# A change to a kernel

A Trainium2 kernel in raw Bass. Each change is traced through the code before it is run; then its result is given, and at the end why.

## The inputs

From the reference program:

~~~python
kernel_name = 'mk_seq_postln_d1_jaxref_r8_5fa99a'
_drawn_inputs = setup_inputs
def setup_inputs(seed: int=0):
    np.random.seed(seed)
    _w = jnp.asarray
    def _L0_attn_setup():
        import jax, jax.numpy as jnp
        import numpy as np
        from jax import lax
        D_MODEL, D_STATE, D_CONV, EXPAND = (128, 16, 4, 2)
        D_INNER = EXPAND * D_MODEL
        B, L = (2, 256)
        key = jax.random.key(seed)
        ks = jax.random.split(key, 8)
        s_in = 1.0 / np.sqrt(D_MODEL)
        s_xp = 1.0 / np.sqrt(D_INNER)
        x = jax.random.normal(ks[0], (B, L, D_MODEL), dtype=jnp.float32)
        W_in = jax.random.uniform(ks[1], (2 * D_INNER, D_MODEL), minval=-s_in, maxval=s_in)
        conv_w = jax.random.uniform(ks[2], (D_INNER, 1, D_CONV), minval=-0.5, maxval=0.5)
        conv_b = jax.random.uniform(ks[3], (D_INNER,), minval=-0.5, maxval=0.5)
        W_xproj = jax.random.uniform(ks[4], (1 + 2 * D_STATE, D_INNER), minval=-s_xp, maxval=s_xp)
        W_dt = jax.random.uniform(ks[5], (D_INNER, 1), minval=-1.0, maxval=1.0)
        b_dt = jax.random.uniform(ks[6], (D_INNER,), minval=-1.0, maxval=1.0)
        A_log = jnp.log(jnp.broadcast_to(jnp.arange(1, D_STATE + 1, dtype=jnp.float32), (D_INNER, D_STATE)))
        D = jnp.ones((D_INNER,), dtype=jnp.float32)
        W_out = jax.random.uniform(ks[7], (D_MODEL, D_INNER), minval=-s_xp, maxval=s_xp)
        return {'x': x, 'W_in': W_in, 'conv_w': conv_w, 'conv_b': conv_b, 'W_xproj': W_xproj, 'W_dt': W_dt, 'b_dt': b_dt, 'A_log': A_log, 'D': D, 'W_out': W_out}
    _L0_attn_in = _L0_attn_setup()
    def _L0_ffn_setup():
        import jax, jax.numpy as jnp
        import numpy as np
        D_MODEL = 128
        HIDDEN = 512
        N_EXPERTS = 8
        TOP_K = 2
        key = jax.random.key(seed)
        k_x, k_r, k_w1, k_w2 = jax.random.split(key, 4)
        x = jax.random.normal(k_x, (2, 128, D_MODEL), dtype=jnp.float32)
        Wr = jax.random.normal(k_r, (D_MODEL, N_EXPERTS), dtype=jnp.float32) * 0.02
        W1 = jax.random.normal(k_w1, (N_EXPERTS, D_MODEL, HIDDEN), dtype=jnp.float32) * 0.02
        W2 = jax.random.normal(k_w2, (N_EXPERTS, HIDDEN, D_MODEL), dtype=jnp.float32) * 0.02
        return {'x': x, 'Wr': Wr, 'W1': W1, 'W2': W2}
    _L0_ffn_in = _L0_ffn_setup()
    _d = {'L0_attn_x': _L0_attn_in['x'], 'L0_attn_W_in': _L0_attn_in['W_in'], 'L0_attn_conv_w': _L0_attn_in['conv_w'], 'L0_attn_conv_b': _L0_attn_in['conv_b'], 'L0_attn_W_xproj': _L0_attn_in['W_xproj'], 'L0_attn_W_dt': _L0_attn_in['W_dt'], 'L0_attn_b_dt': _L0_attn_in['b_dt'], 'L0_attn_A_log': _L0_attn_in['A_log'], 'L0_attn_D': _L0_attn_in['D'], 'L0_attn_W_out': _L0_attn_in['W_out'], 'L0_ffn_Wr': _L0_ffn_in['Wr'], 'L0_ffn_W1': _L0_ffn_in['W1'], 'L0_ffn_W2': _L0_ffn_in['W2']}
    _x0 = _d['L0_attn_x']
    _d['L0_attn_x'] = jax.random.normal(jax.random.fold_in(jax.random.key(seed), 1), (8, 512, 128), dtype=_x0.dtype)
    del _x0
    return _d
def setup_inputs(seed=0):
    import zlib
    import numpy as np
    out = dict(_drawn_inputs(seed))
    spreads = {'L0_attn_D': (1.0, 0.6)}
    factors = {'L0_attn_W_xproj': 8.0, 'L0_attn_W_dt': 8.0, 'L0_attn_b_dt': 8.0, 'L0_attn_A_log': 8.0}
    for name, (base, spread) in spreads.items():
        noise = np.random.default_rng([zlib.crc32(name.encode()), seed]).standard_normal(out[name].shape)
        drawn = base * np.exp(spread * noise) if base else spread * noise
        out[name] = jnp.asarray(drawn.astype(out[name].dtype))
    for name, factor in factors.items():
        out[name] = (out[name] * factor).astype(out[name].dtype)
    return out
~~~

## The kernel

This version passes the check below. Parts that the changes do not touch are left out, as marked.

~~~python
import concourse.bass as bass
from concourse import mybir
from contextlib import ExitStack
F32 = mybir.dt.float32
BF16 = mybir.dt.bfloat16
ALU = mybir.AluOpType
ACT = mybir.ActivationFunctionType
P = 128
B, L, DM = 8, 512, 128
DI, NS, KC = 256, 16, 4
NH = DI // P
TT = L // P
NT = B * TT
EPS = 1e-5
NE, HID = 8, 512
HC = HID // P
RING = 8
NSL = -(-(NT + NE - 1) // RING) * RING
YLAG = 5
BLEAD = 2
PE_CONV0 = 11
PE_CONV1 = 0
PE_DT = 4
PE_BC = 5
PE_OUT = 10
PE_Z0 = 7
PE_Z1 = 10
ACT_Z1 = 11
ACT_CONV0 = 15
ACT_CONV1 = 5
ACT_SILUZ = 5
ACT_DT = 8
ACT_EXP = 8
ACT_BC = 8
ACT_SQ = 9
ACT_SQ3 = 10
ACT_MID = 12
ACT_NORM = 3
ACT_Z0 = 11
DVE_GATE = 3
DVE_LOG = 7
DVE_DELTA = 11
DVE_REST = 8
DVE_LOW = 11
DVE_RES = 11
DVE_STAT = 12
DVE_SHIFT = 15
POOL_NORM = 12
POOL_U = 11
TURN = 24
LAST_CHOOSE = 6
LAST_RANK = 7
LAST_OUT = 7
LAST_RES = 8
LAST_STAT = 8
LAST_SHIFT = 10
LAST_NORM = 8
STAGE = 4
XW = DM + 2
NTOK = NT * P
GT = 4
NG = NT // GT
PARTS = ((0, (B - 2) * TT), ((B - 2) * TT, NT))
EG = PARTS[0][1] // GT
LOG_PQ = [(1.0093576036046876, 1.1060657414085027), (-0.08225355201896584, 3.257478545131043),
          (-1.42473938465796, 2.7021118179052617), (-2.321691391327299, 0.43240818485899907)]
LOG_C = 0.005232626352594947
class Batch:
    def __init__(self, pair, base):
        self.pair, self.base = pair, base
        self.n = 2 * pair + base
        self.turn = pair + base // 2
        self.par = base % 2
        self.first = isinstance(pair, int) and self.n == 0
        self.before_last = isinstance(pair, int) and self.n == B - 2
        self.has_two_before = not (isinstance(pair, int) and self.n < 2)
        self.has_two_more = not (isinstance(pair, int) and self.n > B - 3)
    def step(self, d):
        return Batch(self.pair, self.base + d)
    def unit(self, s):
        return self.n * NS + s
class Tile:
    def __init__(self, ring, base):
        self.n = RING * ring + base
        self.const = isinstance(self.n, int)
        self.k, self.turn = base % RING, ring + base // RING
        self.s = base % STAGE
        self.sturn = RING // STAGE * ring + base // STAGE
def wait(eng, sem, value):
    if isinstance(value, int) and value <= 0:
        return
    eng.wait_ge(sem, value)
def build(nc, x, xT, winN, winzT, conv_w, conv_b, wxT, w_dt, b_dt, a_log, d_skip, woutT, wr, w1, w2, out):
    ctx = ExitStack()
    with ctx:
        def sb(name, shape, dt=F32):
            return ctx.enter_context(nc.sbuf_tensor(name, shape, dt))
        def pb(name, shape, dt=F32):
            return ctx.enter_context(nc.psum_tensor(name, shape, dt))
        def sem(name):
            return ctx.enter_context(nc.semaphore(name))
# ... lines 102 to 109 left out
        A = sb("A", [P, NH, NS])
# ... lines 111 to 147 left out
        csb = sb("csb", [P, NB4, L])
        x1 = sb("x1", [P, NT, XW])
        w1_sb = hs[:, :, :, :].rearrange("p b h t -> p (b h t)")
        w2_sb = hc[:, :, :, :].rearrange("p b h t -> p (b h t)")
        hid = da[:, 0:2, :, :].rearrange("p b h t -> p (b h) t")
        hidT = da[:, 2:4, :, :].rearrange("p b h t -> p (b h) t")
        room = sq[:, :, :, :].rearrange("p a h t -> p (a h t)")
        rows_at, turned_at, res_at = 0, RING * XW, RING * XW + STAGE * P
        xs_sb = room[:, rows_at:turned_at].rearrange("p (i c) -> p i c", c=XW)
        xsT = room[:, turned_at:res_at].rearrange("p (i c) -> p i c", c=P)
        res = room[:, res_at:res_at + STAGE * DM].rearrange("p (i c) -> p i c", c=DM)
        xflat = x1[:, :, :].rearrange("p t c -> p (t c)")
        xTs = x1[:, :, :].rearrange("p (b t) c -> p b (t c)", b=B)
        XS = TT * XW
        wr_sb = sb("wr_sb", [P, NE])
        zero = sb("zero", [P, XW])
        tri = sb("tri", [P, P], BF16)
        ones = sb("ones", [P, P], BF16)
        x1T = sb("x1T", [P, 2, GT * P])
        key8 = sb("key8", [P, NT, NE])
        lgt = sb("lgt", [P, NT, NE])
        m1 = sb("m1", [P, NT])
        m2 = sb("m2", [P, NT])
        kmax = sb("kmax", [P, NT])
        key = sb("key", [P, NT, NE])
        hot = sb("hot", [P, NT, NE])
        hotb = [sb(f"hotb{i}", [P, NE, b - a], BF16) for i, (a, b) in enumerate(PARTS)]
        restl = sb("restl", [P, NT, NE])
        carry = [sb(f"carry{i}", [P, NE, b - a]) for i, (a, b) in enumerate(PARTS)]
        upto = [sb(f"upto{i}", [P, NE, b - a]) for i, (a, b) in enumerate(PARTS)]
# ... lines 178 to 180 left out
        ends = sb("ends", [P, 2, NE])
        first_rows = sb("first_rows", [P, NE])
        room_rows = sb("room_rows", [P, NE])
        after = sb("after", [P, NE])
        jump = sb("jump", [P, NE])
        over = sb("over", [P, NE, PARTS[1][1] - PARTS[1][0]])
        start = sb("start", [P, NE])
        slotf = sb("slotf", [P, NT])
        slot = sb("slot", [P, NT], mybir.dt.uint32)
        tno = sb("tno", [1, NSL, 2 * NE])
        past = sb("past", [1, NSL, 2 * NE])
        share = sb("share", [1, NSL, 2 * NE])
        expf = sb("expf", [1, NSL])
        exps = sb("exps", [1, NSL], mybir.dt.int32)
        wtop = sb("wtop", [P, NT])
        st2 = sb("st2", [P, STAGE, 6])
        mv2 = sb("mv2", [P, STAGE, 2])
        ve2 = sb("ve2", [P, STAGE])
        rs2 = sb("rs2", [P, STAGE])
        num = sb("num", [P, STAGE], mybir.dt.uint32)
        toki = sb("toki", [P, NT], mybir.dt.int32)
        ones_f = sb("ones_f", [P, NE])
        trif = sb("trif", [P, P])
        iot = sb("iot", [P, NT, NE], mybir.dt.int32)
        tnoi = sb("tnoi", [1, NSL, 2 * NE], mybir.dt.int32)
        c_d = nc.dram_tensor("C_rows", (2, NS, L), F32, kind="Internal").ap()
        xs_d = nc.dram_tensor("sorted_tokens", (NSL * P, XW), F32, kind="Internal").ap()
        BU = [pb(f"BU{i}", [P, NH, L]) for i in range(2)]
        CB = pb("CB", [P, L])
        b_bank = lambda s: BU[s % NB4 // 2][:, s % 2, :]
        Y = pb("Y", [P, NH, L])
        PJ = pb("PJ", [P, L])
        s_wc = sem("conv_weights_in")
        s_w = sem("weights_in")
        s_id = sem("ident_made")
        s_pick = sem("pick_made")
        s_shift = sem("shifts_ready")
        s_rows = sem("rows_made")
        s_diag = sem("diag_made")
# ... lines 220 to 259 left out
        s_x1 = sem("x1_ready")
        s_out = [sem(f"stored{i}") for i in range(STAGE)]
        s_we = sem("expert_weights_in")
        s_zc = sem("zero_cleared")
        s_zs = sem("zero_made")
        s_zf = sem("sorted_tokens_cleared")
        s_carry = sem("carry_ones")
        s_lgt = sem("logits_copied")
# ... lines 268 to 280 left out
        s_sc = sem("tokens_sorted")
        s_xs = [sem(f"sorted_tile_in{i}") for i in range(RING)]
        s_tx = sem("sorted_tile_transposed")
        s_txc = sem("sorted_tile_copied")
# ... lines 285 to 296 left out
        block = ctx.enter_context(nc.Block())
        def sequences(eng, body, last):
            body(Batch(0, 0))
            body(Batch(0, 1))
            with eng.Fori(1, B // 2 - 1) as pair:
                body(Batch(pair, 0))
                body(Batch(pair, 1))
            body(Batch(0, B - 2))
            last(Batch(0, B - 1))
        def sorted_tiles(eng, step):
            for i in range(RING):
                step(lambda d, i=i: Tile(0, i + d))
            with eng.Fori(1, NSL // RING - 1) as ring:
                for i in range(RING):
                    step(lambda d, i=i: Tile(ring, i + d))
            for i in range(RING):
                step(lambda d, i=i: Tile(NSL // RING - 1, i + d))
        @block.sync
        def _(sp):
            for dst, src in ((cw[:, :, :], conv_w), (win_nat[:, :, :], winN)):
                sp.dma_start(dst, src).then_inc(s_wc, 16)
            sp.dma_start(xTs[:, 0, KC - 1:KC - 1 + L], xT[:, 0, :]).then_inc(s_xT[0], 16)
            for dst, src in ((cb[:, :], conv_b), (wx[:, :, :], wxT), (wdt[:, :], w_dt), (bdt[:, :], b_dt),
                             (alog[:, :, :], a_log), (winz[:, :], winzT), (dsk[:, :], d_skip),
                             (wout[:, :, :], woutT), (wr_sb[:, :], wr)):
                sp.dma_start(dst, src).then_inc(s_w, 16)
            sp.dma_start(xTs[:, 1:, KC - 1:KC - 1 + L], xT[:, 1:, :]).then_inc(s_xT[1], 16)
            sp.wait_ge(s_zs, 1)
            sp.dma_start(xs_d.rearrange("(j p) c -> p j c", p=P),
                         zero[:, :].unsqueeze(1).to_broadcast([P, NSL, XW])).then_inc(s_zf, 16)
            def load_tokens(b):
                sp.dma_start(xtok[:, b.par, :, :], x[:, bass.ds(b.n * TT, TT), :]).then_inc(s_xt[b.par], 16)
            def c_out(b):
                sp.wait_ge(s_cr, b.n + 1)
                sp.dma_start(c_d[b.par], crow[NS:2 * NS, b.par, :]).then_inc(s_cd, 16)
            def spread_c(b, s):
                if s == 0:
                    sp.wait_ge(s_cd, 16 * (b.n + 1))
                if s % 2 == 1:
                    wait(sp, s_hc, b.unit(s) - NB4 + 2)
                sp.dma_start(csb[:, s % NB4, :],
                             c_d[b.par, s:s + 1, :].to_broadcast([P, L])).then_inc(s_C[s % NB4], 16)
            load_tokens(Batch(0, 0))
            c_out(Batch(0, 0))
            def body(b):
                for s in range(NS):
                    if s == 12 and not b.first:
                        sp.wait_ge(s_oa, b.n)
                    spread_c(b, s)
                    if s == 12:
                        load_tokens(b.step(1))
                    if s == 14:
                        c_out(b.step(1))
            def last_body(b):
                for s in range(NS):
                    spread_c(b, s)
            sequences(sp, body, last_body)
            sp.wait_ge(s_hc, B * NS)
            sp.dma_start(w1_sb.rearrange("p (e h) -> p e h", e=NE), w1).then_inc(s_we, 16)
            sp.wait_ge(s_y, B * NS * NH)
            sp.dma_start(w2_sb.rearrange("p (e k c) -> p e k c", e=NE, k=HC), w2).then_inc(s_we, 16)
            def load_tile(j):
                wait(sp, s_r2, j.n - RING + 1)
                wait(sp, s_num, j.n - RING + 1)
                sp.dma_start(xs_sb[:, j.k, :], xs_d[bass.ds(j.n * P, P), :]).then_inc(s_xs[j.k], 16)
            sp.wait_ge(s_sc, 16 * NT)
            for j in range(RING):
                load_tile(Tile(0, j))
            def step(tile):
                j = tile(RING)
                if not j.const or j.n < NSL:
                    load_tile(j)
            sorted_tiles(sp, step)
        @block.tensor
        def _(pe):
            pe.wait_ge(s_wc, 32)
            for h in range(NH):
                pe.wait_ge(s_diag, (h + 1) * KC)
                for k in range(KC):
                    last = nc.tensor.matmul((PJ, CB)[h][:, k * P:(k + 1) * P], win_nat[:, h, :], diagw[:, h, k, :],
                                            start=True, stop=True)
                last.then_inc(s_wcp, 1)
            pe.wait_ge(s_prep, 1)
            def conv(b, h, taps=range(KC), bank=PJ):
                if 0 in taps:
                    if b.first:
                        pe.wait_ge(s_wcc, h + 1)
                    if h == 0:
                        if b.first:
                            pe.wait_ge(s_xT[0], 16)
                        elif isinstance(b.n, int) and b.n == 1:
                            pe.wait_ge(s_xT[1], 16)
                        wait(pe, s_zr, 2 * b.n)
                    elif not b.first:
                        pe.wait_ge(s_cx, 2 * b.n + 1)
                for k in taps:
                    last = nc.tensor.matmul(bank[:, :], wconv[:, h, k, :], xflat[:, bass.ds(b.n * XS + k, L)],
                                            start=(k == 0), stop=(k == KC - 1))
                if KC - 1 in taps:
                    last.then_inc(s_conv, 1)
            def dt(b):
                pe.wait_ge(s_xc, b.n + 1)
                for h in range(NH):
                    last = nc.tensor.matmul(PJ[:, :], wdtb[:, h, :], xc[:, b.par, h, :],
                                            start=(h == 0), stop=(h == NH - 1))
                last.then_inc(s_dt, 1)
            def bc(b):
                pe.wait_ge(s_xc, b.n + 1)
                wait(pe, s_rest, b.n)
                wait(pe, s_cr, b.n)
                wait(pe, s_oa, b.n - 2)
                for h in range(NH):
                    last = nc.tensor.matmul(CB[0:96, :], wbc[:, h, :, :].rearrange("p a s -> p (a s)"),
                                            xc[:, b.par, h, :], start=(h == 0), stop=(h == NH - 1))
                last.then_inc(s_bc, 1)
            def z(b, h):
                if h == 0:
                    pe.wait_ge(s_dtu, 4 * (b.n + 1))
                else:
                    pe.wait_ge(s_zr, 2 * b.n + 1)
                nc.tensor.matmul(PJ[:, :], winz[:, h * P:(h + 1) * P], xflat[:, bass.ds(b.n * XS + KC - 1, L)],
                                 start=True, stop=True).then_inc(s_z, 1)
            def out_proj(b, bank, tiles=range(TT)):
                if 0 in tiles:
                    pe.wait_ge(s_yg, b.n + 1)
                for j in tiles:
                    for h in range(NH):
                        last = nc.tensor.matmul(bank[:, j * P:(j + 1) * P], yg[:, h, j * P:(j + 1) * P],
                                                wout[:, h, :], start=(h == 0), stop=(h == NH - 1))
                if TT - 1 in tiles:
                    last.then_inc(s_o, 1)
            def spread_b(b, s):
                if s == 0:
                    pe.wait_ge(s_lo, b.n + 1)
                wait(pe, s_ub, b.unit(s) - NB4 + 1)
                nc.tensor.matmul(b_bank(s), pick[:, s, :], parts[:, b.par, :],
                                 start=True, stop=True).then_inc(s_B, 1)
# ... lines 434 to 440 left out
            first = Batch(0, 0)
            conv(first, 0)
            conv(first, 1, bank=BU[0][:, 0, :])
            pe.wait_ge(s_prep, 3)
            pe.wait_ge(s_w, 144)
            dt(first)
            bc(first)
            pe.wait_ge(s_prep, 5)
            z(first, 0)
            pe.wait_ge(s_pick, 1)
            for s in range(BLEAD):
                spread_b(first, s)
            z(first, 1)
            conv(first.step(1), 0)
            def half_slot(b, s, h, more):
                if h == 0 and s + BLEAD < NS:
                    spread_b(b, s + BLEAD)
                elif h == 0 and more:
                    spread_b(b.step(1), s + BLEAD - NS)
                if s >= YLAG:
                    y_sum(b, s - YLAG, h)
                elif not b.first:
                    y_sum(b.step(-1), s - YLAG + NS, h)
            def early_routing(step):
                g, stage = divmod(step, 3)
                if 0 <= g < EG and stage == 0:
                    if g == 0:
                        pe.wait_ge(s_zr, 2 * B)
                    turn_tokens(g, PJ)
                if 0 <= g < EG and stage == 2:
                    if g == 0:
                        pe.wait_ge(s_oa, B - 2)
                    logits(g)
            def body(b):
                nb = b.step(1)
                for s in range(NS):
                    for h in range(NH):
                        half_slot(b, s, h, True)
                        if b.before_last:
                            early_routing(2 * s + h - TURN)
                        if s in (PE_CONV1, PE_CONV1 + 1):
                            conv(nb, 1, [2 * (s - PE_CONV1) + h])
                        if s in (PE_CONV0, PE_CONV0 + 1) and b.has_two_more:
                            conv(b.step(2), 0, [2 * (s - PE_CONV0) + h])
                        if s == PE_DT and h == 1:
                            dt(nb)
                        if s == PE_BC and h == 1:
                            bc(nb)
                        if s in (PE_OUT, PE_OUT + 1) and not b.first:
                            if s == PE_OUT and h == 0:
                                pe.wait_ge(s_rest, b.n + 2)
                                pe.wait_ge(s_cr, b.n + 2)
                            out_proj(b.step(-1), CB, [2 * (s - PE_OUT) + h])
                        if s == PE_Z0 and h == 1:
                            z(nb, 0)
                        if s == PE_Z1 and h == 1:
                            z(nb, 1)
            def last_body(b):
                for s in range(NS):
                    for h in range(NH):
                        half_slot(b, s, h, False)
                        if s in (LAST_OUT, LAST_OUT + 1):
                            if s == LAST_OUT and h == 0:
                                pe.wait_ge(s_lgt, 1)
                            out_proj(b.step(-1), CB, [2 * (s - LAST_OUT) + h])
                        early_routing(2 * (NS + s) + h - TURN)
                        if s == LAST_RANK and h == 1:
                            ranks(0, PJ)
                for s in range(NS - YLAG, NS):
                    for h in range(NH):
                        y_sum(b, s, h)
                pe.wait_ge(s_ub, B * NS)
                pe.wait_ge(s_oa, B - 1)
                turn_tokens(EG, BU[0][:, 0, :])
                pe.wait_ge(s_slot, 1)
                out_proj(b, PJ)
                logits(EG)
# ... lines 518 to 542 left out
            def tile_in(j):
                pe.wait_ge(s_xs[j.k], 16 * (j.turn + 1))
                wait(pe, s_txc, j.n)
                nc.tensor.transpose(CB[:, 0:P], xs_sb[:, j.k, 0:DM], ident[:, :]).then_inc(s_tx, 1)
            def expert(j):
                return pe.value_load(exps[0:1, bass.ds(j.n, 1)], min_val=0, max_val=NE - 1)
# ... lines 549 to 570 left out
            def step(tile):
                j = tile(0)
                if not j.const or j.n + 2 < NSL:
                    tile_in(tile(2))
                if not j.const or j.n + 1 < NSL:
                    up(tile(1))
                turn_hidden(j)
                if not j.const or j.n >= 1:
                    down(tile(-1))
# ... lines 580 to 587 left out
        def _(act):
# ... lines 589 to 597 left out
            def copy_conv(b, h, bank=PJ):
                act.wait_ge(s_conv, 2 * b.n + h + 1)
                nc.scalar.activation(cx[:, h, :], bank[:, :], ACT.Identity, bias=cb[:, h:h + 1]).then_inc(s_cx, 1)
            def silu_x(b):
                act.wait_ge(s_cx, 2 * b.n + 2)
                wait(act, s_y, ((b.n - 2) * NS + 1) * NH)
                nc.scalar.activation(xc[:, b.par, :, :], cx[:, :, :], ACT.Silu).then_inc(s_xc, 1)
            def silu_z(b):
                act.wait_ge(s_zr, 2 * b.n + 2)
                wait(act, s_yg, b.n - 1)
                nc.scalar.activation(sz[:, b.par, :, :], zraw[:, :, :], ACT.Silu).then_inc(s_sz, 1)
            def softplus_in(b):
                act.wait_ge(s_dt, b.n + 1)
                wait(act, s_dl, b.n)
                for h in range(NH):
                    nc.scalar.activation(ex[:, h, :], PJ[:, :], ACT.Abs, scale=wdt[:, h:h + 1],
                                         bias=bdt[:, h:h + 1]).then_inc(s_dtu, 1)
                    nc.scalar.activation(relu[:, h, :], PJ[:, :], ACT.Relu, scale=wdt[:, h:h + 1],
                                         bias=bdt[:, h:h + 1]).then_inc(s_dtu, 1)
            def softplus_exp(b):
                act.wait_ge(s_dtu, 4 * (b.n + 1))
                nc.scalar.activation(ex[:, :, :], ex[:, :, :], ACT.Exp, scale=-1.0).then_inc(s_e, 1)
            def square(b, i):
                act.wait_ge(s_e, b.n + 1)
                nc.scalar.activation(sq[:, i, :, :], ex[:, :, :], ACT.Square, bias=logp[:, i:i + 1]).then_inc(s_sq, 1)
            def bc_high(b):
                act.wait_ge(s_bc, b.n + 1)
                wait(act, s_B, (b.n - 1) * NS)
                nc.scalar.copy(parts[:, b.par, :], CB[0:96, :]).then_inc(s_hi, 1)
            def bc_mid(b):
                act.wait_ge(s_rest, b.n + 1)
                nc.scalar.copy(parts[32:64, b.par, :], rest[32:64, :]).then_inc(s_mid, 1)
                wait(act, s_lo, b.n)
                nc.scalar.copy(mid[64:96, :], rest[64:96, :]).then_inc(s_mid, 1)
            def copy_z(b, h):
                act.wait_ge(s_z, 2 * b.n + h + 1)
                wait(act, s_sz, b.n)
                nc.scalar.copy(zraw[:, h, :], PJ[:, :]).then_inc(s_zr, 1)
            def decay(b, s):
                n = b.unit(s)
                if s == 0:
                    act.wait_ge(s_dl, b.n + 1)
                wait(act, s_h, n - NB4 + 1)
                for h in range(NH):
                    nc.scalar.activation(da[:, s % NB4, h, 1:], delta[:, b.par, h, 1:], ACT.Exp,
                                         scale=A[:, h, s:s + 1]).then_inc(s_a, 1)
            def c_rows(b):
                act.wait_ge(s_bc, b.n + 1)
                for i in range(NB4):
                    wait(act, s_C[i], 16 * (NS // NB4) * (b.n - 1))
                nc.scalar.copy(crow[:, b.par, :], CB[0:2 * NS, :]).then_inc(s_cr, 1)
            def normalize(b):
                act.wait_ge(s_shift, b.n + 1)
                for j in range(TT):
                    nc.scalar.activation(x1[:, bass.ds(b.n * TT + j, 1), 0:DM].rearrange("p a c -> p (a c)"),
                                         rs[:, j, :], ACT.Identity, bias=shifts[:, j:j + 1],
                                         scale=rstd[:, j:j + 1]).then_inc(s_x1, 1)
# ... lines 655 to 660 left out
            square(first, 0)
            bc_high(first)
            c_rows(first)
            square(first, 1)
            square(first, 2)
            bc_mid(first)
            square(first, 3)
            copy_z(first, 0)
            def body(b):
                nb = b.step(1)
                for s in range(NS):
                    decay(b, s)
                    if s == ACT_CONV1:
                        copy_conv(nb, 1)
                        silu_x(nb)
                    if s == ACT_SILUZ:
                        silu_z(b)
                    if s == ACT_DT:
                        softplus_in(nb)
                    if s == ACT_EXP:
                        softplus_exp(nb)
                        square(nb, 0)
                    if s == ACT_BC:
                        bc_high(nb)
                        c_rows(nb)
                    if s == ACT_SQ:
                        square(nb, 1)
                        square(nb, 2)
                    if s == ACT_SQ3:
                        square(nb, 3)
                    if s == ACT_MID:
                        bc_mid(nb)
                    if s == ACT_NORM and b.has_two_before:
                        normalize(b.step(-2))
                    if b.first and s == 1:
                        copy_z(b, 1)
                    if b.first and s == 2:
                        copy_conv(nb, 0)
                    if s == ACT_Z0:
                        copy_z(nb, 0)
                    if s == ACT_Z1:
                        copy_z(nb, 1)
                    if b.before_last:
                        early_copies(s)
                    if s == ACT_CONV0 and b.has_two_more:
                        copy_conv(b.step(2), 0)
            def early_copies(unit):
                for g in range(EG):
                    if unit == (TURN + 3 * g) // 2 + 2:
                        copy_turned(g, PJ)
            def copy_turned(g, bank):
                act.wait_ge(s_xTp, g + 1)
                wait(act, s_lo8, g - 1)
                nc.scalar.copy(x1T[:, g % 2, :], bank[:, :]).then_inc(s_xTc, 1)
            def exp_difference(part):
                a, e = PARTS[part]
                act.wait_ge(s_dd, part + 1)
                nc.scalar.activation(wtop[:, a:e], m2[:, a:e], ACT.Exp).then_inc(s_ed, 1)
            def last_body(b):
                for s in range(NS):
                    decay(b, s)
                    if s == ACT_SILUZ:
                        silu_z(b)
                    if s == ACT_NORM:
                        normalize(b.step(-2))
                    early_copies(NS + s)
                    if s == NS - 1:
                        exp_difference(0)
                normalize(b.step(-1))
# ... lines 730 to 734 left out
            def copy_tile(j):
                act.wait_ge(s_tx, j.n + 1)
                wait(act, s_m1, j.n - STAGE + 1)
                nc.scalar.copy(xsT[:, j.s, :], CB[:, 0:P]).then_inc(s_txc, 1)
            def gelu(j):
                act.wait_ge(s_m1, j.n + 1)
                wait(act, s_th, j.n - STAGE + 1)
                nc.scalar.activation(hid[:, j.s, :], BU[0][:, j.k % 2, :], ACT.Gelu).then_inc(s_ge, 1)
            def step(tile):
                j = tile(0)
                if not j.const or j.n + 2 < NSL:
                    copy_tile(tile(2))
                if not j.const or j.n + 1 < NSL:
                    gelu(tile(1))
            copy_tile(Tile(0, 0))
            copy_tile(Tile(0, 1))
            gelu(Tile(0, 0))
            sorted_tiles(act, step)
        @block.vector
        def _(dve):
# ... lines 755 to 767 left out
            last.then_inc(s_prep, 1)
            nc.vector.tensor_copy(wdtb[:, :, :], wx[:, :, 0:1].to_broadcast([P, NH, P])).then_inc(s_prep, 1)
            for h in range(NH):
                nc.vector.tensor_scalar(diagd[:, h, :], ident[:, :], dsk[:, h:h + 1], None, ALU.mult).then_inc(s_prep, 1)
            dve.wait_ge(s_rows, 5)
            nc.vector.tensor_copy(pick[:, :, :], rows[0:96, 0:NS].unsqueeze(2).to_broadcast([96, NS, P])).then_inc(s_pick, 1)
            dve.wait_ge(s_iot, 5)
            nc.vector.memset(ones[:, :], 1.0).then_inc(s_tri, 1)
# ... lines 776 to 787 left out
            def bc_rest(b):
                dve.wait_ge(s_hi, b.n + 1)
                dve.wait_ge(s_cr, b.n + 1)
                wait(dve, s_mid, 2 * b.n)
                nc.vector.tensor_tensor(rest[:, :], CB[0:96, :], parts[:, b.par, :], ALU.subtract).then_inc(s_rest, 1)
            def bc_low(b):
                dve.wait_ge(s_mid, 2 * b.n + 2)
                nc.vector.tensor_tensor(parts[64:96, b.par, :], rest[64:96, :], mid[64:96, :],
                                        ALU.subtract).then_inc(s_lo, 1)
            def log_step(b, i):
                dve.wait_ge(s_sq, 4 * b.n + i + 1)
                if i:
                    dve.wait_ge(s_lg, 4 * b.n + i)
                before = ex[:, :, :] if i == 0 else sq[:, i - 1, :, :]
                nc.vector.scalar_tensor_tensor(sq[:, i, :, :], sq[:, i, :, :], LOG_PQ[i][1], before,
                                               ALU.add, ALU.mult).then_inc(s_lg, 1)
            def make_delta(b):
                dve.wait_ge(s_lg, 4 * b.n + 4)
                wait(dve, s_a, (b.n - 1) * NS * NH)
                nc.vector.scalar_tensor_tensor(delta[:, b.par, :, :], sq[:, 3, :, :], LOG_C, relu[:, :, :],
                                               ALU.mult, ALU.add).then_inc(s_dl, 1)
            def make_ub(b, s):
# ... lines 810 to 813 left out
                wait(dve, s_hc, n - NB4 + 1)
                nc.vector.tensor_tensor(hs[:, s % NB4, :, :], b_bank(s).unsqueeze(1).to_broadcast([P, NH, L]),
                                        u[:, b.par, :, :], ALU.mult).then_inc(s_ub, 1)
            def scan(b, s):
# ... lines 818 to 823 left out
            def unit(b, s, more):
                if s + 1 < NS:
                    make_ub(b, s + 1)
                elif more:
                    make_ub(b.step(1), 0)
                scan(b, s)
            def gate(b):
                dve.wait_ge(s_y, (b.n + 1) * NS * NH)
                dve.wait_ge(s_sz, b.n + 1)
                wait(dve, s_o, b.n)
                nc.vector.tensor_tensor(yg[:, :, :], Y[:, :, :], sz[:, b.par, :, :], ALU.mult).then_inc(s_yg, 1)
            def add_residual(b, bank=CB):
                dve.wait_ge(s_o, b.n + 1)
                dve.wait_ge(s_xt[b.par], 16 * (b.turn + 1))
                wait(dve, s_x1, TT * b.n)
                nc.vector.tensor_tensor(rs[:, :, :].rearrange("p j c -> p (j c)"), bank[:, :],
                                        xtok[:, b.par, :, :].rearrange("p j c -> p (j c)"),
                                        ALU.add).then_inc(s_oa, 1)
# ... lines 842 to 859 left out
            first = Batch(0, 0)
            log_step(first, 0)
            bc_rest(first)
            log_step(first, 1)
            log_step(first, 2)
            bc_low(first)
            log_step(first, 3)
            make_delta(first)
            dve.wait_ge(s_dl, 1)
            nc.vector.tensor_tensor(u[:, 0, :, :], delta[:, 0, :, :], xc[:, 0, :, :], ALU.mult).then_inc(s_u, 1)
            make_ub(first, 0)
            def body(b):
                nb = b.step(1)
                post = not b.first
                for s in range(NS):
                    unit(b, s, True)
                    if s == DVE_GATE and post:
                        gate(b.step(-1))
                    if DVE_LOG <= s < DVE_LOG + 4:
                        log_step(nb, s - DVE_LOG)
                    if s == DVE_REST:
                        bc_rest(nb)
                    if s == DVE_LOW:
                        bc_low(nb)
                    if s == DVE_DELTA:
                        make_delta(nb)
                    if s == DVE_RES and post:
                        add_residual(b.step(-1))
                    if s == DVE_STAT and post:
                        stats(b.step(-1))
                        mean_var(b.step(-1))
                    if s == DVE_SHIFT and post:
                        shift(b.step(-1))
            steps = [0]
            def link(ins):
                steps[0] += 1
                ins.then_inc(s_rt, 1)
                dve.wait_ge(s_rt, steps[0])
            AX = mybir.AxisListType.X
            def token_numbers():
                dve.wait_ge(s_z, 2 * B)
                nc.vector.tensor_copy(x1[:, :, DM + 1:DM + 2], toki[:, :].unsqueeze(2)).then_inc(s_tok, 1)
            def choose(part):
                a, e = PARTS[part]
                n = e - a
                def per_tile(v):
                    return v.unsqueeze(2).to_broadcast([P, n, NE])
                lg, k, ht = lgt[:, a:e, :], key[:, a:e, :], hot[:, a:e, :]
                dve.wait_ge(s_lo8, e // GT)
# ... lines 909 to 920 left out
            def weigh(part):
                a, e = PARTS[part]
                dve.wait_ge(s_ed, part + 1)
                link(nc.vector.tensor_scalar(wtop[:, a:e], wtop[:, a:e], 1.0, None, ALU.add))
                nc.vector.reciprocal(x1[:, a:e, DM:DM + 1], wtop[:, a:e].unsqueeze(2)).then_inc(s_wt, 1)
            def count(part, bank):
                n = NE * (PARTS[part][1] - PARTS[part][0])
# ... lines 928 to 943 left out
            def full_tiles():
                link(nc.vector.tensor_single_scalar(cnti[:, :], cnti[:, :], 7, ALU.logical_shift_right))
            def place_early():
# ... lines 947 to 955 left out
                link(nc.vector.tensor_tensor(pos[0][:, :, :], pos[0][:, :, :],
                                             first_rows[:, :].unsqueeze(2).to_broadcast([P, NE, n]), ALU.add))
                to_slots(0)
            def place_late():
                n = PARTS[1][1] - PARTS[1][0]
                last_early = upto[0][:, :, PARTS[0][1] - PARTS[0][0] - 1]
                def per_expert(v):
                    return v.unsqueeze(2).to_broadcast([P, NE, n])
# ... lines 964 to 986 left out
            def last_body(b):
                for s in range(NS):
                    unit(b, s, False)
                    if s == 1:
                        token_numbers()
                    if s == LAST_CHOOSE:
                        choose(0)
                    if s == NS - 1:
                        weigh(0)
                    if s == DVE_GATE:
                        gate(b.step(-1))
                    if s == LAST_RES:
                        add_residual(b.step(-1))
                    if s == LAST_STAT:
                        stats(b.step(-1))
                        mean_var(b.step(-1))
                    if s == LAST_SHIFT:
                        shift(b.step(-1))
                place_early()
                gate(b)
                add_residual(b, PJ)
                stats(b)
                mean_var(b)
                shift(b)
# ... lines 1011 to 1015 left out
            def copy_hidden(j):
                dve.wait_ge(s_th, j.n + 1)
                wait(dve, s_m2, j.n - STAGE + 1)
                nc.vector.tensor_copy(hidT[:, j.s, :], BU[1][:, j.k % 2, :]).then_inc(s_thc, 1)
            def add_expert(j):
                dve.wait_ge(s_m2, j.n + 1)
                wait(dve, s_out[j.s], 16 * j.sturn)
                nc.vector.scalar_tensor_tensor(res[:, j.s, :], Y[:, j.k % 2, 0:DM], xs_sb[:, j.k, DM:DM + 1],
                                               xs_sb[:, j.k, 0:DM], ALU.mult, ALU.add).then_inc(s_r2, 1)
# ... lines 1025 to 1030 left out
            def variance2(j):
                dve.wait_ge(s_mv2, j.n + 1)
                wait(dve, s_pw, j.n - STAGE + 1)
                nc.vector.tensor_scalar(ve2[:, j.s:j.s + 1], mv2[:, j.s, 1:2], EPS, None, ALU.add).then_inc(s_ve2, 1)
            def final_norm(j):
# ... lines 1036 to 1038 left out
            def step(tile):
                j = tile(0)
                if not j.const or j.n + 1 < NSL:
                    copy_hidden(tile(1))
                add_expert(j)
                if not j.const or j.n >= 2:
                    final_norm(tile(-2))
                stats2(j)
                variance2(j)
            copy_hidden(Tile(0, 0))
            sorted_tiles(dve, step)
            final_norm(Tile(0, NSL - 2))
            final_norm(Tile(0, NSL - 1))
        @block.gpsimd
        def _(pool):
            nc.gpsimd.memset(ident[:, :], 0.0).then_inc(s_id, 1)
            pool.wait_ge(s_id, 1)
            nc.gpsimd.affine_select(out=ident[:, :], in_=ident[:, :], compare_op=ALU.not_equal, fill=1.0, base=0,
                                    pattern=[[-1, P]], channel_multiplier=1).then_inc(s_id, 1)
            nc.gpsimd.memset(half_neg[:, :], -0.5).then_inc(s_rows, 1)
            nc.gpsimd.memset(rows[:, :], 0.0).then_inc(s_rows, 1)
            for i in range(3):
                pool.wait_ge(s_rows, i + 2)
                nc.gpsimd.affine_select(out=rows[:, :], in_=rows[:, :], compare_op=ALU.not_equal, fill=1.0,
                                        base=-2 * NS * i, pattern=[[-1, 2 * NS]],
                                        channel_multiplier=1).then_inc(s_rows, 1)
            nc.gpsimd.memset(zero[:, :], 0.0).then_inc(s_zc, 1)
            pool.wait_ge(s_zc, 1)
            nc.gpsimd.memset(zero[:, DM + 1:DM + 2], float(NTOK)).then_inc(s_zs, 1)
            nc.gpsimd.iota(iot[:, :, :], pattern=[[0, NT], [-1, NE]], base=NE, channel_multiplier=0).then_inc(s_iot, 1)
            nc.gpsimd.memset(trif[:, :], 1.0).then_inc(s_iot, 1)
            pool.wait_ge(s_iot, 2)
            nc.gpsimd.affine_select(out=trif[:, :], in_=trif[:, :], compare_op=ALU.is_gt, fill=0.0, base=0,
                                    pattern=[[1, P]], channel_multiplier=-1).then_inc(s_iot, 1)
            pool.wait_ge(s_iot, 3)
            nc.gpsimd.iota(tnoi[:, :, :], pattern=[[1, NSL], [0, 2 * NE]], base=0, channel_multiplier=0).then_inc(s_iot, 1)
            nc.gpsimd.iota(toki[:, :], pattern=[[P, NT]], base=0, channel_multiplier=1).then_inc(s_iot, 1)
            pool.wait_ge(s_iot, 5)
            def times_c(b, s):
                n = b.unit(s)
                pool.wait_ge(s_h, n + 1)
                pool.wait_ge(s_C[s % NB4], 16 * (NS // NB4 * b.n + s // NB4 + 1))
                wait(pool, s_y, NH * (n - NB4 + 1))
                nc.gpsimd.tensor_tensor(hc[:, s % NB4, :, :], hs[:, s % NB4, :, :],
                                        csb[:, s % NB4, :].unsqueeze(1).to_broadcast([P, NH, L]),
                                        ALU.mult).then_inc(s_hc, 1)
            def make_u(b):
                pool.wait_ge(s_dl, b.n + 1)
                wait(pool, s_ub, NS * (b.n - 1))
                nc.gpsimd.tensor_tensor(u[:, b.par, :, :], delta[:, b.par, :, :], xc[:, b.par, :, :],
                                        ALU.mult).then_inc(s_u, 1)
            def norm(b):
                wait(pool, s_x1, TT * b.n)
                pool.wait_ge(s_ve, 2 * b.n + 2)
                nc.gpsimd.tensor_tensor(rstd[:, :], vare[:, :], half_neg[:, :], ALU.pow).then_inc(s_rstd, 1)
            def body(b):
                post = not b.first
                for s in range(NS):
                    times_c(b, s)
                    if s == POOL_U:
                        make_u(b.step(1))
                    if s == POOL_NORM and post:
                        norm(b.step(-1))
            def last_body(b):
                for s in range(NS):
                    times_c(b, s)
                    if s == LAST_NORM:
                        norm(b.step(-1))
                pool.wait_ge(s_tok, 1)
                pool.wait_ge(s_zf, 16)
                pool.wait_ge(s_slot, 1)
                pool.wait_ge(s_wt, 1)
                pool.wait_ge(s_x1, PARTS[0][1])
                for t in range(*PARTS[0]):
                    if t == POOL_LAST_NORM:
                        norm(b)
                    rows_out(t)
                pool.wait_ge(s_slot, 2)
                pool.wait_ge(s_wt, 2)
                pool.wait_ge(s_x1, NT)
                for t in range(*PARTS[1]):
                    rows_out(t)
            def rows_out(t):
                nc.gpsimd.indirect_dma_start(xs_d, bass.IndirectOffsetOnAxis(ap=slot[:, t:t + 1], axis=0),
                                             x1[:, t, :], None).then_inc(s_sc, 16)
            POOL_LAST_NORM = 8
            sequences(pool, body, last_body)
            def scatter(n):
                pool.wait_ge(s_fin, n + 1)
                pool.wait_ge(s_num, n + 1)
                nc.gpsimd.indirect_dma_start(out, bass.IndirectOffsetOnAxis(ap=num[:, n % STAGE:n % STAGE + 1], axis=0),
                                             res[:, n % STAGE, :], None, bounds_check=NTOK - 1,
                                             oob_is_err=False).then_inc(s_out[n % STAGE], 16)
            for n in range(NSL):
                if n >= 2:
                    scatter(n - 2)
                pool.wait_ge(s_ve2, n + 1)
                wait(pool, s_fin, n - STAGE + 1)
                nc.gpsimd.tensor_tensor(rs2[:, n % STAGE:n % STAGE + 1], ve2[:, n % STAGE:n % STAGE + 1],
                                        half_neg[:, 0:1], ALU.pow).then_inc(s_pw, 1)
            scatter(NSL - 2)
            scatter(NSL - 1)
            for k in range(STAGE):
                pool.wait_ge(s_out[k], 16 * NSL // STAGE)
def kernel(**inputs):
    import numpy as np
    import concourse.bacc as bacc
    from concourse.bass_utils import run_bass_kernel_spmd
    nc = bacc.Bacc("TRN2", target_bir_lowering=False, num_devices=1)
    w = {k[3:]: np.asarray(v) for k, v in inputs.items()}
    halves = lambda a: np.ascontiguousarray(a.reshape(NH, P, -1).transpose(1, 0, 2))
    x = w["attn_x"].reshape(B * TT, P, DM)
    arrays = {
        "x": np.ascontiguousarray(x.transpose(1, 0, 2)),
        "xT": np.ascontiguousarray(w["attn_x"].transpose(2, 0, 1)),
        "winN": halves(w["attn_W_in"][:DI]),
# ... lines 1155 to 1167 left out
    args = [nc.dram_tensor(f"in_{k}", v.shape, mybir.dt.from_np(v.dtype), kind="ExternalInput").ap()
            for k, v in arrays.items()]
    out = nc.dram_tensor("out_dram", (NTOK, DM), F32, kind="ExternalOutput").ap()
# ... lines 1171 to 1174 left out
~~~

## The check

Each version is built for the chip and then run in the instruction-level simulator with its race detector on. The run must end, and the outputs must be finite and agree with the reference within bounds. A version can fail by a data race, a semaphore race, a deadlock, NaN or inf, wrong values, a read of memory that it has not written, or a refusal by the build. The simulator fills memory that was never written with NaN and refuses most reads of bytes that still belong to an earlier tile.

## Change 1, to the kernel above

~~~diff
--- before.py
+++ after.py
@@ -15,7 +15,8 @@
 NE, HID = 8, 512
 HC = HID // P
 RING = 8
-NSL = -(-(NT + NE - 1) // RING) * RING
+NSL = NT + NE - 1
+RINGS = -(-NSL // RING)
 YLAG = 5
 BLEAD = 2
 PE_CONV0 = 11
@@ -47,6 +48,7 @@
 DVE_SHIFT = 15
 POOL_NORM = 12
 POOL_U = 11
+LATE = 1
 TURN = 24
 LAST_CHOOSE = 6
 LAST_RANK = 7
@@ -72,6 +74,7 @@
         self.turn = pair + base // 2
         self.par = base % 2
         self.first = isinstance(pair, int) and self.n == 0
+        self.late = LATE if self.first else 0
         self.before_last = isinstance(pair, int) and self.n == B - 2
         self.has_two_before = not (isinstance(pair, int) and self.n < 2)
         self.has_two_more = not (isinstance(pair, int) and self.n > B - 3)
@@ -204,7 +207,7 @@
         iot = sb("iot", [P, NT, NE], mybir.dt.int32)
         tnoi = sb("tnoi", [1, NSL, 2 * NE], mybir.dt.int32)
         c_d = nc.dram_tensor("C_rows", (2, NS, L), F32, kind="Internal").ap()
-        xs_d = nc.dram_tensor("sorted_tokens", (NSL * P, XW), F32, kind="Internal").ap()
+        xs_d = nc.dram_tensor("sorted_tokens", (RINGS * RING * P, XW), F32, kind="Internal").ap()
         BU = [pb(f"BU{i}", [P, NH, L]) for i in range(2)]
         CB = pb("CB", [P, L])
         b_bank = lambda s: BU[s % NB4 // 2][:, s % 2, :]
@@ -306,11 +309,11 @@
         def sorted_tiles(eng, step):
             for i in range(RING):
                 step(lambda d, i=i: Tile(0, i + d))
-            with eng.Fori(1, NSL // RING - 1) as ring:
+            with eng.Fori(1, RINGS - 1) as ring:
                 for i in range(RING):
                     step(lambda d, i=i: Tile(ring, i + d))
-            for i in range(RING):
-                step(lambda d, i=i: Tile(NSL // RING - 1, i + d))
+            for i in range(NSL - RING * (RINGS - 1)):
+                step(lambda d, i=i: Tile(RINGS - 1, i + d))
         @block.sync
         def _(sp):
             for dst, src in ((cw[:, :, :], conv_w), (win_nat[:, :, :], winN)):
@@ -323,7 +326,7 @@
             sp.dma_start(xTs[:, 1:, KC - 1:KC - 1 + L], xT[:, 1:, :]).then_inc(s_xT[1], 16)
             sp.wait_ge(s_zs, 1)
             sp.dma_start(xs_d.rearrange("(j p) c -> p j c", p=P),
-                         zero[:, :].unsqueeze(1).to_broadcast([P, NSL, XW])).then_inc(s_zf, 16)
+                         zero[:, :].unsqueeze(1).to_broadcast([P, RINGS * RING, XW])).then_inc(s_zf, 16)
             def load_tokens(b):
                 sp.dma_start(xtok[:, b.par, :, :], x[:, bass.ds(b.n * TT, TT), :]).then_inc(s_xt[b.par], 16)
             def c_out(b):
@@ -450,8 +453,6 @@
             pe.wait_ge(s_pick, 1)
             for s in range(BLEAD):
                 spread_b(first, s)
-            z(first, 1)
-            conv(first.step(1), 0)
             def half_slot(b, s, h, more):
                 if h == 0 and s + BLEAD < NS:
                     spread_b(b, s + BLEAD)
@@ -478,22 +479,27 @@
                         half_slot(b, s, h, True)
                         if b.before_last:
                             early_routing(2 * s + h - TURN)
-                        if s in (PE_CONV1, PE_CONV1 + 1):
-                            conv(nb, 1, [2 * (s - PE_CONV1) + h])
-                        if s in (PE_CONV0, PE_CONV0 + 1) and b.has_two_more:
-                            conv(b.step(2), 0, [2 * (s - PE_CONV0) + h])
-                        if s == PE_DT and h == 1:
+                        k = s - b.late
+                        if b.first and s == 0 and h == 1:
+                            z(b, 1)
+                        if b.first and s == 1:
+                            conv(nb, 0, [2 * h, 2 * h + 1])
+                        if k - b.late in (PE_CONV1, PE_CONV1 + 1):
+                            conv(nb, 1, [2 * (k - b.late - PE_CONV1) + h])
+                        if k in (PE_CONV0, PE_CONV0 + 1) and b.has_two_more:
+                            conv(b.step(2), 0, [2 * (k - PE_CONV0) + h])
+                        if k == PE_DT and h == 1:
                             dt(nb)
-                        if s == PE_BC and h == 1:
+                        if k == PE_BC and h == 1:
                             bc(nb)
                         if s in (PE_OUT, PE_OUT + 1) and not b.first:
                             if s == PE_OUT and h == 0:
                                 pe.wait_ge(s_rest, b.n + 2)
                                 pe.wait_ge(s_cr, b.n + 2)
                             out_proj(b.step(-1), CB, [2 * (s - PE_OUT) + h])
-                        if s == PE_Z0 and h == 1:
+                        if k == PE_Z0 and h == 1:
                             z(nb, 0)
-                        if s == PE_Z1 and h == 1:
+                        if k == PE_Z1 and h == 1:
                             z(nb, 1)
             def last_body(b):
                 for s in range(NS):
@@ -670,39 +676,40 @@
                 nb = b.step(1)
                 for s in range(NS):
                     decay(b, s)
-                    if s == ACT_CONV1:
+                    k = s - b.late
+                    if k == ACT_CONV1:
                         copy_conv(nb, 1)
                         silu_x(nb)
-                    if s == ACT_SILUZ:
+                    if k == ACT_SILUZ:
                         silu_z(b)
-                    if s == ACT_DT:
+                    if k == ACT_DT:
                         softplus_in(nb)
-                    if s == ACT_EXP:
+                    if k == ACT_EXP:
                         softplus_exp(nb)
                         square(nb, 0)
-                    if s == ACT_BC:
+                    if k == ACT_BC:
                         bc_high(nb)
                         c_rows(nb)
-                    if s == ACT_SQ:
+                    if k == ACT_SQ:
                         square(nb, 1)
                         square(nb, 2)
-                    if s == ACT_SQ3:
+                    if k == ACT_SQ3:
                         square(nb, 3)
-                    if s == ACT_MID:
+                    if k == ACT_MID:
                         bc_mid(nb)
                     if s == ACT_NORM and b.has_two_before:
                         normalize(b.step(-2))
-                    if b.first and s == 1:
+                    if b.first and s == 2:
                         copy_z(b, 1)
-                    if b.first and s == 2:
+                    if b.first and s == 4:
                         copy_conv(nb, 0)
-                    if s == ACT_Z0:
+                    if k == ACT_Z0:
                         copy_z(nb, 0)
-                    if s == ACT_Z1:
+                    if k == ACT_Z1:
                         copy_z(nb, 1)
                     if b.before_last:
                         early_copies(s)
-                    if s == ACT_CONV0 and b.has_two_more:
+                    if s == min(ACT_CONV0 + b.late, NS - 1) and b.has_two_more:
                         copy_conv(b.step(2), 0)
             def early_copies(unit):
                 for g in range(EG):
@@ -873,15 +880,16 @@
                 post = not b.first
                 for s in range(NS):
                     unit(b, s, True)
+                    k = s - b.late
                     if s == DVE_GATE and post:
                         gate(b.step(-1))
-                    if DVE_LOG <= s < DVE_LOG + 4:
-                        log_step(nb, s - DVE_LOG)
-                    if s == DVE_REST:
+                    if DVE_LOG <= k < DVE_LOG + 4:
+                        log_step(nb, k - DVE_LOG)
+                    if k == DVE_REST:
                         bc_rest(nb)
-                    if s == DVE_LOW:
+                    if k == DVE_LOW:
                         bc_low(nb)
-                    if s == DVE_DELTA:
+                    if k == DVE_DELTA:
                         make_delta(nb)
                     if s == DVE_RES and post:
                         add_residual(b.step(-1))
@@ -1095,7 +1103,7 @@
                 post = not b.first
                 for s in range(NS):
                     times_c(b, s)
-                    if s == POOL_U:
+                    if s - b.late == POOL_U:
                         make_u(b.step(1))
                     if s == POOL_NORM and post:
                         norm(b.step(-1))
@@ -1139,7 +1147,7 @@
             scatter(NSL - 2)
             scatter(NSL - 1)
             for k in range(STAGE):
-                pool.wait_ge(s_out[k], 16 * NSL // STAGE)
+                pool.wait_ge(s_out[k], 16 * len(range(k, NSL, STAGE)))
 def kernel(**inputs):
     import numpy as np
     import concourse.bacc as bacc
~~~

### Trace

1. The hunks in order.
- Constants: `NSL` goes from 40 to 32 + 7 = 39, `RINGS` = 5, and `LATE = 1` is added. `Batch.late` is 1 only for batch 0.
- `xs_d` and its zero fill use `RINGS * RING` = 40 tiles, as before. `tno`, `past`, `share`, `expf`, `exps` and `tnoi` shrink to 39 entries.
- `sorted_tiles`: the `Fori` is over 1..3 and the last ring has 39 - 32 = 7 steps.
- TensorE: `z(first, 1)` and `conv(first.step(1), 0)` leave the prologue for slots 0 and 1 of batch 0. `conv(nb, 1)` moves two slots later; `dt`, `bc`, both `z(nb, ·)` and `conv(b.step(2), 0)` move one. Bank PJ and `s_zr`, `s_cx`, `s_conv`, `s_z` are involved.
- ScalarE: batch-0 work moves one slot, `copy_z(b, 1)` goes to slot 2, `copy_conv(nb, 0)` to slot 4, and `copy_conv(b.step(2), 0)` stays at 15 through `min`.
- VectorE: `log_step`, `bc_rest`, `bc_low` and `make_delta` move one slot. GpSimd: `make_u` goes to slot 12, and the final `s_out` waits are counted per slot.

2. Are 39 tiles enough? Tokens number 4096 = 32·128 and there are 8 experts. The sum of rounded-up tiles is at most 32 + 7 = 39. The old formula had the same `NT + NE - 1` before rounding to the ring. The slot arithmetic (place_early, place_late, to_slots, count, ranks, expert_of_tiles) is left out or partly so; the printed bound allows 39, and `xs_d` still has room for 40.

3. `sorted_tiles` on the SP queue. Ring 0 loads tiles 8..15; the prologue loaded 0..7. In the `Fori`, `j.const` is false, so `not j.const` always loads. Ring 3, i = 7 gives `tile(8)`: n = 24 + 15 = 39, which is beyond `NSL` - 1 = 38. Is this out of bounds? The read covers rows 39·128 to 5119, and `xs_d` has 5·8·128 = 5120 rows. Is it unwritten memory? The fill broadcasts `RINGS * RING` = 40 tiles under `s_zf`, Pool waits `s_zf` ≥ 16 before scattering, and SP waits `s_sc` ≥ 16·32. The bytes are written and ordered.

4. Does that extra load overwrite a live row of `xs_sb`? It goes to slot 7 after `s_r2` ≥ 39 - 8 + 1 = 32 and `s_num` ≥ 32, so tile 31 is done with there. The last ring has tiles 32..38, slots 0..6. Nobody touches slot 7 again, and nobody waits on the fifth increment of `s_xs[7]`. In the last ring the SP tests compare 40..46 with 39 and load nothing. This closes as an idle load.

5. The other engines in the last ring. TensorE: `tile_in` runs to j + 2 = 38 at i = 4, `up` to 38 at i = 5, both guarded. `expert` reads `exps` entry at most 38 of 39. In ring 3, i = 7 the reach is 33, so the unguarded form is safe. ScalarE uses the same guards. VectorE: `copy_hidden` to 38, `final_norm(tile(-2))` to 36, then `NSL - 2` = 37 and 38. `Tile(0, 38)` has s = 2 and k = 6, matching `Tile(4, 6)`. TensorE's tail after its step is left out.

6. Pool's tail. The loop scatters 0..36, then 37 and 38. Per slot the counts are 10, 10, 10, 9 (slot 3: 3, 7, …, 35). `16 * len(range(k, NSL, STAGE))` gives 160, 160, 160, 144. The old expression would give 156, but it is replaced. These totals are met exactly.

7. PJ in batch 0, early slots. The prologue ends with `z(first, 0)` in PJ and B 0, 1 spread. Slot 0: B 2, then `z(b, 1)` after `s_zr` ≥ 1; `copy_z(first, 0)` stands before ScalarE's body, so this comes. Slot 1: B 3, then `conv(nb, 0, [0, 1])` and `[2, 3]`. Tap 0 waits `s_xT[1]` ≥ 16 (n is the integer 1) and `s_zr` ≥ 2. The second copy is ScalarE's slot 2; decays 0..2 have no positive `s_h` wait. TensorE blocks briefly and then proceeds.

8. Slots 2 and 3: `k - b.late` = 0 and 1, so taps are 0, 1 then 2, 3 of `conv(nb, 1)`. Tap 0 waits `s_cx` ≥ 3, met by `copy_conv(nb, 0)` in ScalarE slot 4. Is there a cycle? Before it stands `decay(0, 4)`, waiting `s_h` ≥ 1. That scan needs ub 0 and VectorE first does `make_ub` 1; B 0 to 3 were issued at or before slot 1, and B 4 precedes the conv in slot 2. `copy_conv` itself needs `s_conv` ≥ 3: conv(0,0), conv(0,1), conv(1,0). All are issued, so no cycle. scan and make_ub are partly left out; their unseen waits are not touched.

9. Slot 5, h = 1: `dt(nb)` waits `s_xc` ≥ 2, from `silu_x(nb)` in ScalarE slot 6, after `copy_conv(nb, 1)` with `s_conv` ≥ 4 (slot 3). Decay 6 needs `s_h` ≥ 3, hence B up to 3; B up to 7 is issued. PJ is overwritten only after `s_xc`, which follows `s_cx` ≥ 4, so the conv bank has been read.

10. Slots 6 to 8: `bc(nb)` waits `s_rest`, `s_cr` ≥ 1, from the prologue. `z(nb, 0)` at slot 8 waits `s_dtu` ≥ 8, from `softplus_in` in ScalarE slot 9. Decay 9 needs `s_h` ≥ 6, which needs ub up to 6 and `s_hc` ≥ 3; B up to 10 is out by then. Pool's `times_c` 0..2 have no positive `s_y` wait. This closes.

11. VectorE from slot 8: `log_step(nb, 0)` waits `s_sq` ≥ 5, made in ScalarE slot 9, while scan 8 has run. Steps 1..3 at slots 9, 10, 11 pair with squares at ScalarE slots 10, 10, 11. `bc_rest` at 9 waits `s_hi`, `s_cr` ≥ 2 from ScalarE slot 9. `bc_low` at 12 waits `s_mid` ≥ 4 from ScalarE slot 13; decay 13 needs `s_h` ≥ 10 and scan 12 precedes `bc_low`. `make_delta` follows with `s_lg` ≥ 8. Pool's `make_u` at 12 waits `s_dl` ≥ 2; `times_c` 0..12 stand before it, more than the `s_hc` ≥ 10 that `make_ub` 13 asks. No cycle.

12. Late slots: `z(nb, 1)` at 11 waits `s_zr` ≥ 3, from `copy_z(nb, 0)` in ScalarE slot 12, where decay 12 needs `s_h` ≥ 9. `conv(b.step(2), 0)` at slots 12 and 13 (four taps) waits `s_zr` ≥ 4, also ScalarE slot 12. `copy_conv` at slot 15 waits `s_conv` ≥ 5, the right count. Without `min` it would fall at slot 16 and be lost; with it, batch 1's `conv(nb, 1)` finds `s_cx` ≥ 5.

13. CB in batch 0: `out_proj` is skipped for `b.first`, so the moved `bc(nb)` has no new neighbour there. The Trainium skill's PSUM page says two engines on one bank and quadrant collide; in PJ each writer above waits for the previous reader's completion semaphore. `copy_z(nb, 0)` waits `s_sz` ≥ 1 from `silu_z` at slot 6, so `zraw` is safe. `c_out` at SP slot 14 waits `s_cr` ≥ 2 from ScalarE slot 9.

14. Weighing: no fault was met. The riskiest new access is the idle load of tile 39, closed by `xs_d` and its fill staying at `RINGS * RING` tiles. Next is the retimed `conv(nb, 1)`, closed by `s_cx` ≥ 3 with its copy in slot 4. Remaining doubt lies in left-out routing code that uses `NSL`. The forecast is a pass.

Verdict before the run: it passes the check (chance of passing: 88 in 100).

### Result

The version failed with a semaphore race.

~~~text
SemaphoreRace: The program ends on core 0 but no engine of the core is ordered after these semaphore increments. Wait for each on core 0 before the program ends (a plain Pool drain also waits for Pool's own DMAs):
  semaphore $184 sorted_tile_in7: SP (I-448) (incremented it to 80)
~~~

## Trying a fix

Step 4 found the unwaited increment but closed it as idle: SP's tile-39 load takes `s_xs[7]` (`sorted_tile_in7`) to 16·5 = 80. No engine waits for 80. The repair must supply that wait; SP, after `sorted_tiles(sp, step)`, has no later work to delay.

~~~diff
--- before.py
+++ after.py
@@ -371,4 +371,6 @@
                     load_tile(j)
             sorted_tiles(sp, step)
+            for k in range(NSL - RING * (RINGS - 1), RING):
+                sp.wait_ge(s_xs[k], 16 * RINGS)
         @block.tensor
         def _(pe):
~~~

The range holds only slot 7, and five loads of 16 reach exactly 80, so the wait ends and orders SP after the last load. That load waits only for `s_r2` and `s_num` of tile 31, which do not depend on the new wait, so no cycle arises. The message names one semaphore only. The remaining risk is a check of values after the race check, resting on left-out routing code that uses `NSL`. Chance of passing: 92 in 100.

The patched version passed the check.

The run confirms that one wait on SP to the final count is enough for the check; the patched version was not run on a chip. The patch cures the fault: SP now ends after the last load has completed. It gives up no part of the change, and SP has no later work that the wait could hold back. The wait is not the only repair, as "must supply that wait" suggests: leaving out the load of tile 39 would remove the increment itself, but that was not run. The idle load of tile 39 itself stays. The printed code shows no second place to mend.

## Why change 1 failed

The rule that decides the case is that some engine must be ordered after every DMA's increment before the program ends; it comes from the message. Before the change tile 39 was a real tile, so TensorE's `tile_in` waited for its load. With `NSL` at 39 that wait is gone, while the symbolic ring keeps `j.const` false and the load in place.

For a chip the harm is unclear: the load writes a dead slot from filled rows, and no later tile reads it.

The trace in hindsight. Step 4 held the whole fault and dismissed it: "nobody waits on the fifth increment of `s_xs[7]`", then "This closes as an idle load". It tested only whether the bytes could do damage and assumed that an increment without a waiter is harmless.

The printed code pointed the other way: Pool ends with `pool.wait_ge(s_out[k], ...)` for every k, waits that guard nothing later in the program and order the last DMAs before its end.

Step 14 repeats the error by calling the load closed because `xs_d` and its fill stay at `RINGS * RING` tiles; that answers bounds and unwritten memory, not completion. Step 3's arithmetic for tile 39 is right. The runs do not contradict the retiming steps 7 to 13: the patched version keeps those lines.

To carry over. When a loop count stops being a multiple of the ring, list each prefetch that a symbolic loop still issues past the end. For its semaphore increment, as for every other DMA's, find what orders some engine after it before the program ends; a wait for the final value is the plainest way.
